# A change to a kernel

A Trainium2 kernel in raw Bass. Each change is traced through the code before it is run; then its result is given, and at the end why.

## The inputs

From the reference program:

~~~python
kernel_name = 'mk_cond_resid_d2_seqx_r2_b08f0a'
~~~

The reference program's inputs, by name, type and shape:

~~~text
x: float32 [128, 128, 512]
cond_1024: float32 [128, 512]
L0_cond_conv_b: float32 [512]
L0_cond_Wp: float32 [512, 128]
L0_cond_bp: float32 [128]
L0_cond_Ws: float32 [512, 64]
L0_cond_bs: float32 [64]
L0_cond_A_log: float32 [64]
L0_cond_dt_log: float32 [64]
L0_cond_Wo: float32 [64, 512]
L0_cond_bo: float32 [512]
L1_cond_Wx: float32 [512, 512]
L1_cond_Wh: float32 [512, 512]
L1_cond_b: float32 [512]
~~~

## The kernel

This version passes the check below. Parts that the changes do not touch are left out, as marked.

~~~python
from contextlib import ExitStack
import concourse.bass as bass
from concourse import mybir
F32 = mybir.dt.float32
F32R = mybir.dt.float32r
U32 = mybir.dt.uint32
ALU = mybir.AluOpType
ACT = mybir.ActivationFunctionType
BATCH = 128
TIME = 128
D = 512
# ... lines 12 to 30 stand in the diff
        engine.wait_ge(sem, value)
def build(nc, x_rev, x_dtb, hankel, h0_t, vectors, Wp, Ws, Wo, Wx, Wh, b, out):
    ctx = ExitStack()
    with ctx:
        def sb(stack, name, shape, dt=F32):
            return stack.enter_context(nc.sbuf_tensor(name, shape, dt))
        def sem(name):
# ... lines 38 to 109 stand in the diff
        turn_done = sem("turn_done")
        turn_copied = sem("turn_copied")
        wp_loaded = sem("wp_loaded")
        proj_done = sem("proj_done")
        proj_added = sem("proj_added")
        ident_zero = sem("ident_zero")
        ident_ready = sem("ident_ready")
        vec_loaded = sem("vec_loaded")
        ws_wo_loaded = sem("ws_wo_loaded")
        rate_step = sem("rate_step")
        rate_act = sem("rate_act")
# ... lines 121 to 136 stand in the diff
        u_done = sem("u_done")
        ulo_ready = sem("ulo_ready")
        usum_ready = sem("usum_ready")
        c_ready = sem("c_ready")
        v_ready = sem("v_ready")
        s_ready = sem("s_ready")
        y_ready = sem("y_ready")
        yhi_ready = sem("yhi_ready")
        ylo_ready = sem("ylo_ready")
        wo_done = sem("wo_done")
        x1_ready = sem("x1_ready")
        x1hi_ready = sem("x1hi_ready")
        x1lo_ready = sem("x1lo_ready")
# ... lines 150 to 153 left out
        hthi_ready = sem("hthi_ready")
        htlo_ready = sem("htlo_ready")
        out_ready = sem("out_ready")
        stored = [sem(f"stored{i}") for i in range(2)]
        def groups(engine, body):
            body(0, 0, True, False)
            body(1, 1, True, False)
            with engine.Fori(1, GROUPS // 2 - 1) as pair:
                body(2 * pair, 0, False, False)
# ... lines 163 to 202 stand in the diff
                    load_x(g + 2, par)
                for s in range(0, G, 1 if last else G):
# ... lines 205 to 211 stand in the diff
        @block.gpsimd
        def _(pool):
            nc.gpsimd.memset(ident[:], 0.0).then_inc(ident_zero, 1)
            pool.wait_ge(ident_zero, 1)
# ... lines 216 to 271 stand in the diff
                    x1_rest(g, par)
                    x_rest(g + 1, 1 - par)
            x1_rest(GROUPS - 1, 1)
        @block.scalar
        def _(act):
            nc.scalar.preload_act_table_set("natural_log_exp_and_others")
            act.wait_ge(rate_step, 1)
            nc.scalar.activation(rates_e[:], rates[:, 0:2], ACT.Exp).then_inc(rate_act, 1)
            act.wait_ge(rate_act, 1)
# ... lines 281 to 287 stand in the diff
                nc.scalar.activation(turned_slot(c, m), turn_bank(c, m)[:], ACT.Identity, bias=conv_b[:, c:c + 1])\
                  .then_inc(turn_copied, 1)
            act.wait_ge(vec_loaded, DMA)
            act.wait_ge(weights_ready, 2)
            for m in range(0, BANKS, 2):
                copy_conv(0, m)
            for c in range(KC - 1):
                for m in range(BANKS):
# ... lines 296 to 302 stand in the diff
            def tanh_c(g, par):
# ... lines 304 to 352 stand in the diff
                    act.wait_ge(zsum_ready, t + 1)
                    nc.scalar.activation(h_f[:], z_f[:], ACT.Tanh).then_inc(h_ready, 1)
                    if s == 2 and not last:
                        y_copy(g + 1)
                    act.wait_ge(ht_done, t + 1)
                    nc.scalar.copy(hT_hi[:], HB[s % 2][:].rearrange("p (c b) -> p c b", c=KC)).then_inc(hthi_ready, 1)
                    if last:
                        continue
                    if s == 0:
                        u_copy(g + 1)
                        tanh_c(g + 1, 1 - par)
                    if s == 2:
                        x1_copy(g + 1, 1 - par)
                    if s == 1 and not (isinstance(g, int) and g == GROUPS - 2):
                        split_x(g + 2, par)
# ... lines 368 to 375 stand in the diff
            dve.wait_ge(rate_act, 2)
            nc.vector.scalar_tensor_tensor(out=rates_e[:], in0=logs, scalar=0.0, in1=rates[:, 2:4], op0=ALU.max, op1=ALU.add)\
# ... lines 378 to 387 stand in the diff
            def copy_conv(c, m):
# ... lines 389 to 395 stand in the diff
                cols = bass.ts(m, 512)
                if c == 0:
                    nc.vector.tensor_scalar(bc[:, cols], proj_bank(c, m)[:], bp_c[:, m % 2:m % 2 + 1], None, ALU.add)\
                      .then_inc(proj_added, 1)
                else:
                    nc.vector.tensor_tensor(bc[:, cols], proj_bank(c, m)[:], bc[:, cols], ALU.add).then_inc(proj_added, 1)
            for m in range(1, BANKS, 2):
                copy_conv(0, m)
            for c in range(KC - 1):
                for m in range(BANKS):
                    if m % 2:
                        copy_conv(c + 1, m)
# ... lines 408 to 431 stand in the diff
                nc.vector.scalar_tensor_tensor(out=u_sum[rows, :], in0=UB[0:N, :], scalar=bs_c, in1=u_lo[:],
                                               op0=ALU.add, op1=ALU.add).then_inc(usum_ready, 1)
                dve.wait_ge(usum_ready, g + 1)
                cols = bass.ds(g * (G * BATCH), G * BATCH)
                nc.vector.tensor_tensor(v_f[N:P].rearrange("p t b -> p (t b)"), u_sum[rows, :], bc[rows, cols], ALU.mult)\
                  .then_inc(v_ready, 1)
                dve.wait_ge(v_ready, g + 1)
            def state(g, s):
                if isinstance(g, int) and g == 0 and s == 0:
                    nc.vector.tensor_copy(s_f[N:P, 0], v_f[N:P, 0]).then_inc(s_ready, 1)
                else:
                    dve.wait_ge(s_ready, G * g + s)
                    nc.vector.scalar_tensor_tensor(out=s_f[N:P, s], in0=s_f[N:P, (s - 1) % G], scalar=decay,
                                                   in1=v_f[N:P, s], op0=ALU.mult, op1=ALU.add).then_inc(s_ready, 1)
# ... lines 446 to 452 stand in the diff
                nc.vector.tensor_tensor(y_hl[0:N, :], y_f[N:P, :], f(y_hl[N:P, :]), ALU.subtract).then_inc(ylo_ready, 1)
            def x1_sum(g, par, chunks):
                if 0 in chunks:
                    if isinstance(g, int):
# ... lines 457 to 479 stand in the diff
                    turned_h = HB[s % 2][:].rearrange("p (c b) -> p c b", c=KC)
                    dve.wait_ge(z_done, t + 1)
                    nc.vector.tensor_tensor(z_f[:], ZB[s % 2][:], b_rows[:], ALU.add).then_inc(zsum_ready, 1)
                    if s == 2 and not last:
                        y_rest(g + 1)
                    dve.wait_ge(hthi_ready, t + 2)
# ... lines 486 to 492 stand in the diff
                    if s == 0:
                        u_to_v(g + 1, 1 - par)
                        state(g + 1, 0)
                        state(g + 1, 1)
                    if s == 1:
                        state(g + 1, 2)
                        state(g + 1, 3)
# ... lines 500 to 505 stand in the diff
            pe.wait_ge(ident_ready, 1)
            def convolution(c, m):
                for d in range(PER_BANK * m, PER_BANK * (m + 1)):
# ... lines 509 to 536 stand in the diff
                convolution(0, m)
            pe.wait_ge(wp_loaded, DMA)
            for c in range(KC - 1):
                for m in range(BANKS):
                    turn(c, m)
                    convolution(c + 1, m)
# ... lines 543 to 553 stand in the diff
                for k in range(KC):
                    nc.tensor.matmul(UB[:], ws_hl[:, k], x_hi[:, k], start=(k == 0), stop=False)
            def u_second(g):
                pe.wait_ge(xlo_ready, g + 1)
# ... lines 558 to 569 stand in the diff
                for k in range(KC):
                    if after is not None:
                        pe.wait_ge(x1hi_ready, after + k + 1)
                    nc.tensor.matmul(z, x1_hi[:, k, s], wx_hi[:, k], start=(k == 0), stop=False)
                    nc.tensor.matmul(z, x1_hi[:, k, s], wx_lo[:, k], start=False, stop=False)
            def z_second(s, stop=False):
                z = ZB[s % 2][:]
                for k in range(KC):
                    mm = nc.tensor.matmul(z, x1_lo[:, k, s], wx_hi[:, k], start=False, stop=stop and k == KC - 1)
                return mm
            def z_recur(t, s, stop=True):
                z = ZB[s % 2][:]
                pe.wait_ge(hthi_ready, t + 1)
                for k in range(KC):
                    nc.tensor.matmul(z, hT_hi[:, k], wh_hi[:, k], start=False, stop=False)
                    nc.tensor.matmul(z, hT_hi[:, k], wh_lo[:, k], start=False, stop=False)
                pe.wait_ge(htlo_ready, t + 1)
# ... lines 587 to 600 stand in the diff
                for s in range(G):
                    t = g * G + s
                    end = last and s == G - 1
                    ahead = (s + 1) % G
                    if not end:
                        z_first(ahead, after=KC * (g + 1) if ahead == 0 else None)
                    pe.wait_ge(h_ready, t + 1)
                    for k in range(KC):
                        mm = nc.tensor.transpose(HB[s % 2][:, bass.ts(k, P)], h_f[:, bass.ts(k, P)], ident[:])
                    mm.then_inc(ht_done, 1)
# ... lines 611 to 616 stand in the diff
                    if ahead == 0:
# ... lines 618 to 624 stand in the diff
    import numpy as np
    import concourse.bacc as bacc
    from concourse.bass_utils import run_bass_kernel_spmd
    x = np.asarray(inputs["x"])
    cond = np.asarray(inputs["cond_1024"])
    zeros = np.zeros((D, TIME - 1), cond.dtype)
    Wp, bp, bo = (np.asarray(inputs[name]) for name in ("L0_cond_Wp", "L0_cond_bp", "L0_cond_bo"))
    other = np.r_[N:P, 0:N]
    def halves(a):
        return np.concatenate([a, a], axis=0)
    arrays = {
        "x_rev": x.transpose(1, 2, 0)[::-1],
        "x_dtb": x.transpose(2, 1, 0),
        "hankel": np.concatenate([zeros, cond[::-1].T, zeros[:, :1]], axis=1).reshape(D // 2, 2, 2 * P).swapaxes(1, 2),
        "h0_t": cond.T,
        "vectors": np.concatenate([bo.reshape(KC, P).T, np.stack([bp, bp[other]], axis=1),
                                   np.stack([halves(inputs[name]) for name in
                                             ("L0_cond_bs", "L0_cond_A_log", "L0_cond_dt_log")], axis=1),
                                   np.asarray(inputs["L0_cond_conv_b"]).reshape(KC, P).T], axis=1),
        "Wp": np.concatenate([Wp, Wp[:, 0:N]], axis=1),
        "Ws": inputs["L0_cond_Ws"],
        "Wo": inputs["L0_cond_Wo"],
        "Wx": inputs["L1_cond_Wx"],
        "Wh": inputs["L1_cond_Wh"],
# ... lines 649 to 655 stand in the diff
    }
    out = nc.dram_tensor("out", (D, TIME, BATCH), F32, kind="ExternalOutput").ap()
    build(nc, **args, out=out)
    result = run_bass_kernel_spmd(nc, [arrays], core_ids=[0])
    return result.results[0]["out"].transpose(2, 1, 0)
~~~

## The check

Each version is built for the chip and then run in the instruction-level simulator with its race detector on. The run must end, and the outputs must be finite and agree with the reference within bounds. A version can fail by a data race, a semaphore race, a deadlock, NaN or inf, wrong values, a read of memory that it has not written, or a refusal by the build. The simulator fills memory that was never written with NaN and refuses most reads of bytes that still belong to an earlier tile.

## Change 1, to the kernel above

~~~diff
--- before.py
+++ after.py
@@ -12,19 +12,20 @@
 N = 64
 P = 128
 KC = D // P
-RING = 8
+RING = 4
 CH = 8
 PER_BANK = 4
 BANKS = P // PER_BANK
 G = 4
 GROUPS = TIME // G
 SOFT_SLOTS = 4
+LAST = KC - 1
 VECTORS = 2 * KC + 5
 WP = 3 * N
 SLOTS = 3
 PAIRS = BANKS // 2
 LAG = 2
-LOAD = 3 * 16
+LOAD = 2 * 16
 DMA = 16
 def wait(engine, sem, value):
     if not isinstance(value, int) or value > 0:
@@ -38,72 +39,90 @@
             return ctx.enter_context(nc.semaphore(name))
         bank = [ctx.enter_context(nc.psum_tensor(f"bank{i}", [P, 512], F32)) for i in range(8)]
         CONV = bank[0:4]
-        TURN, PROJ = bank[4:6] + bank[0:2], bank[6:8] + bank[2:4]
+        TURN, PROJ = bank[4:6], bank[6:8]
+        LAST_TURN, LAST_PROJ = bank[0:2], bank[2:4]
         ZB, HB, XB, UB = bank[0:2], bank[2:4], bank[6:8] + bank[4:6], bank[5]
+        FIRST_XB = (bank[6], bank[5], bank[6], bank[5])
         bc = sb(ctx, "bc", [P, TIME * BATCH])
         ident = sb(ctx, "ident", [P, P])
         wp = sb(ctx, "wp", [P, KC, WP])
         turned = sb(ctx, "turned", [P, SLOTS, 512])
-        ws_f = turned[:, 2, 0:KC * N].rearrange("p (c n) -> p c n", c=KC)
-        wo_f = turned[:, 1]
         vec = sb(ctx, "vec", [P, VECTORS])
         bo_c, bp_c, bs_c, logs = vec[:, 0:KC], vec[:, KC:KC + 2], vec[0:N, KC + 2:KC + 3], vec[:, KC + 3:KC + 5]
         conv_b = vec[:, KC + 5:]
         rates = sb(ctx, "rates", [P, 4])
         rates_e = sb(ctx, "rates_e", [P, 2])
         ws_hl = sb(ctx, "ws_hl", [P, KC, 2 * N], F32R)
+        wx_hi = sb(ctx, "wx_hi", [P, KC, D], F32R)
+        wh_hi = sb(ctx, "wh_hi", [P, KC, D], F32R)
+        hT_hi = sb(ctx, "hT_hi", [P, KC, BATCH], F32R)
+        with ExitStack() as unsplit:
+            wx_f = sb(unsplit, "wx_f", [P, KC, D])
+            wh_f = sb(unsplit, "wh_f", [P, KC, D])
+            h0_f = sb(unsplit, "h0_f", [P, KC, BATCH])
+            wo_f = sb(unsplit, "wo_f", [P, D])
+            ws_f = sb(unsplit, "ws_f", [P, KC, N])
+        wx_lo = sb(ctx, "wx_lo", [P, KC, D], F32R)
+        wh_lo = sb(ctx, "wh_lo", [P, KC, D], F32R)
+        hT_lo = sb(ctx, "hT_lo", [P, KC, BATCH], F32R)
+        wo_lo = sb(ctx, "wo_lo", [P, D], F32R)
         wo_hi = sb(ctx, "wo_hi", [P, D], F32R)
-        wo_lo = sb(ctx, "wo_lo", [P, D], F32R)
+        soft_kept = sb(ctx, "soft_kept", [P, SOFT_SLOTS, 512])
         with ExitStack() as first:
-            t_ring = sb(first, "t_ring", [P, RING, CH // 2, TIME, 2])
-            x_ring = sb(first, "x_ring", [P, RING, CH, BATCH])
             conv = sb(first, "conv", [P, P, P])
-        wx_hi = sb(ctx, "wx_hi", [P, KC, D], F32R)
-        wx_lo = sb(ctx, "wx_lo", [P, KC, D], F32R)
-        wh_hi = sb(ctx, "wh_hi", [P, KC, D], F32R)
-        wh_lo = sb(ctx, "wh_lo", [P, KC, D], F32R)
-        with ExitStack() as splitting:
-            w_f = sb(splitting, "w_f", [P, KC, D])
-        x_hi = sb(ctx, "x_hi", [P, KC, G, BATCH], F32R)
-        hT_hi = sb(ctx, "hT_hi", [P, KC, BATCH], F32R)
-        hT_lo = sb(ctx, "hT_lo", [P, KC, BATCH], F32R)
-        b_rows = sb(ctx, "b_rows", [P, D])
-        h0_f = sb(ctx, "h0_f", [P, KC, BATCH])
-        x_f = sb(ctx, "x_f", [P, 2, KC, G, BATCH])
-        x_lo = sb(ctx, "x_lo", [P, KC, G, BATCH], F32R)
-        x1_f = sb(ctx, "x1_f", [P, 2, KC, G, BATCH])
-        x1_hi = sb(ctx, "x1_hi", [P, KC, G, BATCH], F32R)
-        x1_lo = sb(ctx, "x1_lo", [P, KC, G, BATCH], F32R)
-        h_f = sb(ctx, "h_f", [P, D])
-        z_f = sb(ctx, "z_f", [P, D])
+            ring = sb(first, "ring", [P, RING, 2, CH * P])
+        x1_f1 = sb(ctx, "x1_f1", [P, KC, G, BATCH])
         u_lo = sb(ctx, "u_lo", [N, G * BATCH])
         u_sum = sb(ctx, "u_sum", [P, G * BATCH])
-        c_f = sb(ctx, "c_f", [P, G * BATCH])
         v_f = sb(ctx, "v_f", [P, G, BATCH])
         s_f = sb(ctx, "s_f", [P, G, BATCH])
         y_f = sb(ctx, "y_f", [P, G * BATCH])
         y_hl = sb(ctx, "y_hl", [P, G * BATCH], F32R)
-        soft = [x_f[:, 1, i].rearrange("p t b -> p (t b)") for i in range(SOFT_SLOTS)]
+        x1_f0 = sb(ctx, "x1_f0", [P, KC, G, BATCH])
+        x1_hi = sb(ctx, "x1_hi", [P, KC, G, BATCH], F32R)
+        x_f1 = sb(ctx, "x_f1", [P, KC, G, BATCH])
+        b_rows = sb(ctx, "b_rows", [P, D])
+        z_f = sb(ctx, "z_f", [P, D])
+        h_f = sb(ctx, "h_f", [P, D])
+        c_f = sb(ctx, "c_f", [P, G * BATCH])
+        with ExitStack() as gap:
+            soft_end = sb(gap, "soft_end", [P, 6, 512])
+            x1_lo = sb(gap, "x1_lo", [P, KC, G, BATCH], F32R)
+            x_f0 = sb(gap, "x_f0", [P, KC, G, BATCH])
+            x_hi = sb(gap, "x_hi", [P, KC, G, BATCH], F32R)
+            x_lo = sb(gap, "x_lo", [P, KC, G, BATCH], F32R)
+        x_f, x1_f = (x_f0, x_f1), (x1_f0, x1_f1)
+        def soft(q):
+            if q < 4 or 8 <= q < 13:
+                return x1_f1[:, q % 4].rearrange("p t b -> p (t b)")
+            return soft_kept[:, q % 4] if q < 8 else soft_end[:, q - 12]
         def rows_of_b(par):
             return slice(N, P) if par else slice(0, N)
         def rows_of_c(par):
             return rows_of_b(1 - par)
         def f(ap):
             return ap.bitcast(F32)
+        def t_part(slot):
+            return ring[:, slot, 0].rearrange("p (j l i) -> p j l i", j=CH // 2, i=2)
+        def x_part(slot):
+            return ring[:, slot, 1].rearrange("p (d b) -> p d b", d=CH)
         def conv_room(c, m):
-            if c % 2:
+            if c % 2 == 0:
                 return conv[:, bass.ts(m, PER_BANK)]
-            return conv[:, :, bass.ts(m, PER_BANK)].rearrange("p l d -> p d l")
+            return conv[:, :, bass.ts(m, PER_BANK)]
+        def conv_out(c, m):
+            if c % 2 == 0:
+                return CONV[m % 4][:].rearrange("p (d l) -> p d l", d=PER_BANK)
+            return CONV[m % 4][:].rearrange("p (d l) -> p l d", d=PER_BANK)
         def conv_at(c, t):
-            return conv[:, :, t] if c % 2 else conv[:, t]
+            return conv[:, :, t] if c % 2 == 0 else conv[:, t]
         def turn_bank(c, m):
-            return TURN[m % 4] if c == KC - 1 else TURN[m % 2]
+            return LAST_TURN[m % 2] if c == LAST else TURN[m % 2]
         def proj_bank(c, m):
-            return PROJ[m % 4] if c == KC - 1 else PROJ[m % 2]
+            return LAST_PROJ[m % 2] if c == LAST else PROJ[m % 2]
         def turned_slot(c, m):
             return turned[:, (BANKS * c + m) % SLOTS]
         ring_loaded = [sem(f"ring_loaded{i}") for i in range(RING)]
-        t_zero = sem("t_zero")
         conv_done = sem("conv_done")
         conv_copied_act = sem("conv_copied_act")
         conv_copied_dve = sem("conv_copied_dve")
@@ -121,16 +140,14 @@
         wo_scaled = sem("wo_scaled")
         wx_loaded = sem("wx_loaded")
         wh_loaded = sem("wh_loaded")
-        late_loaded = sem("late_loaded")
+        h0_loaded = sem("h0_loaded")
+        b_loaded = sem("b_loaded")
         pool_step = sem("pool_step")
         weights_ready = sem("weights_ready")
         abs_ready = sem("abs_ready")
-        abs_odd_ready = sem("abs_odd_ready")
         exp_ready = sem("exp_ready")
         ln_ready = sem("ln_ready")
-        max_ready = sem("max_ready")
         b_ready = sem("b_ready")
-        last_b_ready = sem("last_b_ready")
         x_loaded = [sem(f"x_loaded{i}") for i in range(2)]
         xhi_ready = sem("xhi_ready")
         xlo_ready = sem("xlo_ready")
@@ -163,40 +180,38 @@
                 body(2 * pair + 1, 1, False, False)
             body(GROUPS - 2, 0, False, False)
             body(GROUPS - 1, 1, False, True)
-        def toeplitz(row, column, n):
-            return bass.AP(hankel.tensor, 2 * (row + column) + n * (CH // 2 * 4 * P),
-                           [[2, N], [4 * P, CH // 2], [1, 2 * (TIME - column)]])
+        def toeplitz(n):
+            return bass.AP(hankel.tensor, n * (CH // 2 * 4 * P), [[2, P], [4 * P, CH // 2], [1, 2 * TIME]])
         block = ctx.enter_context(nc.Block())
         @block.sync
         def _(sp):
             def load_ring(n, slot):
-                for row, column in ((0, N), (N, 0)):
-                    sp.dma_start(t_ring[row:row + N, slot, :, column:, :].rearrange("p j l i -> p j (l i)"),
-                                 toeplitz(row, column, n)).then_inc(ring_loaded[slot], DMA)
-                sp.dma_start(x_ring[:, slot], x_rev[:, bass.ds(n * CH, CH), :]).then_inc(ring_loaded[slot], DMA)
+                sp.dma_start(ring[:, slot, 0].rearrange("p (j k) -> p j k", j=CH // 2), toeplitz(n)).then_inc(ring_loaded[slot], DMA)
+                sp.dma_start(x_part(slot), x_rev[:, bass.ds(n * CH, CH), :]).then_inc(ring_loaded[slot], DMA)
             for n in range(RING):
                 load_ring(n, n)
                 if n == 1:
                     sp.dma_start(vec[:], vectors).then_inc(vec_loaded, DMA)
-                    sp.dma_start(wo_f[0:N, :], Wo).then_inc(ws_wo_loaded, DMA)
-                    sp.dma_start(ws_f, Ws.rearrange("(c p) n -> p c n", p=P)).then_inc(ws_wo_loaded, DMA)
             sp.dma_start(wp[:], Wp.rearrange("(c p) n -> p c n", p=P)).then_inc(wp_loaded, DMA)
             for n in range(RING, D // CH):
                 sp.wait_ge(conv_done, CH // PER_BANK * (n - RING + 1))
                 load_ring(n, n % RING)
-            sp.wait_ge(conv_done, BANKS * KC)
-            sp.dma_start(w_f[:], Wx.rearrange("(c p) n -> p c n", p=P)).then_inc(wx_loaded, DMA)
+                if n == 20:
+                    sp.dma_start(wo_f[0:N, :], Wo).then_inc(ws_wo_loaded, DMA)
+                    sp.dma_start(ws_f[:], Ws.rearrange("(c p) n -> p c n", p=P)).then_inc(ws_wo_loaded, DMA)
+                if n == 24:
+                    sp.dma_start(wx_f[:], Wx.rearrange("(c p) n -> p c n", p=P)).then_inc(wx_loaded, DMA)
+                if n == 28:
+                    sp.dma_start(wh_f[:], Wh.rearrange("(c p) n -> p c n", p=P)).then_inc(wh_loaded, DMA)
+                    sp.dma_start(h0_f[:], h0_t.rearrange("(c p) b -> p c b", p=P)).then_inc(h0_loaded, DMA)
             def load_x(g, slot):
-                sp.dma_start(x_f[:, slot], x_dtb[:, bass.ds(g * G, G), :].rearrange("(c p) t b -> p c t b", p=P))\
+                sp.dma_start(x_f[slot][:], x_dtb[:, bass.ds(g * G, G), :].rearrange("(c p) t b -> p c t b", p=P))\
                   .then_inc(x_loaded[slot], DMA)
+            sp.wait_ge(conv_done, BANKS * KC - 4)
             load_x(0, 0)
-            sp.dma_start(b_rows[:], b.partition_broadcast(P)).then_inc(late_loaded, DMA)
-            sp.dma_start(h0_f[:], h0_t.rearrange("(c p) b -> p c b", p=P)).then_inc(late_loaded, DMA)
-            sp.wait_ge(weights_ready, 3)
-            sp.dma_start(w_f[:], Wh.rearrange("(c p) n -> p c n", p=P)).then_inc(wh_loaded, DMA)
-            sp.wait_ge(b_ready, BANKS - 2)
-            sp.wait_ge(last_b_ready, 2)
+            sp.wait_ge(turn_done, BANKS * LAST + 24)
             load_x(1, 1)
+            sp.dma_start(b_rows[:], b.partition_broadcast(P)).then_inc(b_loaded, DMA)
             def stores_and_loads(g, par, first, last):
                 if not (last or (isinstance(g, int) and g == GROUPS - 2)):
                     sp.wait_ge(x1_ready, KC * (g + 1))
@@ -205,7 +220,7 @@
                     n = 1 if last else G
                     sp.wait_ge(out_ready, G * g + s + n)
                     sp.dma_start(out[:, bass.ds(g * G + s, n), :].rearrange("(c p) t b -> p c t b", p=P),
-                                 x1_f[:, par, :, s:s + n]).then_inc(stored[par], DMA)
+                                 x1_f[par][:, :, s:s + n]).then_inc(stored[par], DMA)
             groups(sp, stores_and_loads)
             sp.wait_ge(stored[0], DMA * (GROUPS // 2))
             sp.wait_ge(stored[1], DMA * (GROUPS // 2 - 1 + G))
@@ -216,56 +231,44 @@
             nc.gpsimd.affine_select(out=ident[:], in_=ident[:], compare_op=ALU.not_equal, fill=1.0, base=0,
                                     pattern=[[-1, P]], channel_multiplier=1).then_inc(ident_ready, 1)
             pool.wait_ge(ws_wo_loaded, 2 * DMA)
-            nc.gpsimd.tensor_copy(ws_hl[:, :, 0:N], ws_f).then_inc(pool_step, 1)
+            nc.gpsimd.tensor_copy(ws_hl[:, :, 0:N], ws_f[:]).then_inc(pool_step, 1)
             pool.wait_ge(wo_scaled, 2)
-            nc.gpsimd.tensor_copy(wo_hi[:], wo_f).then_inc(pool_step, 1)
+            nc.gpsimd.tensor_copy(wo_hi[:], wo_f[:]).then_inc(pool_step, 1)
             pool.wait_ge(pool_step, 2)
-            nc.gpsimd.tensor_tensor(ws_hl[:, :, N:2 * N], ws_f, f(ws_hl[:, :, 0:N]), ALU.subtract)\
+            nc.gpsimd.tensor_tensor(ws_hl[:, :, N:2 * N], ws_f[:], f(ws_hl[:, :, 0:N]), ALU.subtract)\
               .then_inc(weights_ready, 1)
-            nc.gpsimd.tensor_tensor(wo_lo[:], wo_f, f(wo_hi[:]), ALU.subtract).then_inc(weights_ready, 1)
-            pool.wait_ge(conv_done, BANKS * KC)
+            nc.gpsimd.tensor_tensor(wo_lo[:], wo_f[:], f(wo_hi[:]), ALU.subtract).then_inc(weights_ready, 1)
             pool.wait_ge(wx_loaded, DMA)
-            nc.gpsimd.tensor_copy(wx_hi[:], w_f[:]).then_inc(pool_step, 1)
+            nc.gpsimd.tensor_copy(wx_hi[:], wx_f[:]).then_inc(pool_step, 1)
             pool.wait_ge(pool_step, 3)
-            nc.gpsimd.tensor_tensor(wx_lo[:], w_f[:], f(wx_hi[:]), ALU.subtract).then_inc(weights_ready, 1)
+            nc.gpsimd.tensor_tensor(wx_lo[:], wx_f[:], f(wx_hi[:]), ALU.subtract).then_inc(weights_ready, 1)
             pool.wait_ge(wh_loaded, DMA)
-            nc.gpsimd.tensor_copy(wh_hi[:], w_f[:]).then_inc(pool_step, 1)
+            nc.gpsimd.tensor_copy(wh_hi[:], wh_f[:]).then_inc(pool_step, 1)
             pool.wait_ge(pool_step, 4)
-            nc.gpsimd.tensor_tensor(wh_lo[:], w_f[:], f(wh_hi[:]), ALU.subtract).then_inc(weights_ready, 1)
-            pool.wait_ge(late_loaded, 2 * DMA)
+            nc.gpsimd.tensor_tensor(wh_lo[:], wh_f[:], f(wh_hi[:]), ALU.subtract).then_inc(weights_ready, 1)
+            pool.wait_ge(h0_loaded, DMA)
             nc.gpsimd.tensor_copy(hT_hi[:], h0_f[:]).then_inc(hthi_ready, 1)
-            pool.wait_ge(weights_ready, 4)
-            pool.wait_ge(x_loaded[0], DMA)
-            nc.gpsimd.tensor_copy(x_hi[:], x_f[:, 0]).then_inc(xhi_ready, 1)
             pool.wait_ge(hthi_ready, 1)
             nc.gpsimd.tensor_tensor(hT_lo[:], h0_f[:], f(hT_hi[:]), ALU.subtract).then_inc(htlo_ready, 1)
-            pool.wait_ge(turn_done, BANKS * KC)
-            def soft_max(q, par):
-                pool.wait_ge(abs_odd_ready if par else abs_ready, q + 1)
-                pool.wait_ge(max_ready if par else xlo_ready, 1)
-                v = bc[rows_of_b(par), bass.ds((2 * q + par) * 512, 512)]
-                nc.gpsimd.tensor_scalar(v, v, 0.0, None, ALU.max).then_inc(max_ready, 1)
-            def soft_sum(q, par, slot):
-                pool.wait_ge(ln_ready, q + 1)
-                pool.wait_ge(max_ready, 2)
-                wait(pool, last_b_ready, par)
-                v = bc[rows_of_b(par), bass.ds((2 * q + par) * 512, 512)]
-                nc.gpsimd.tensor_tensor(v, v, slot[rows_of_b(par), :], ALU.add).then_inc(last_b_ready, 1)
+            def split_x(g, par):
+                pool.wait_ge(x_loaded[par], DMA)
+                wait(pool, u_done, g)
+                nc.gpsimd.tensor_copy(x_hi[:], x_f[par][:]).then_inc(xhi_ready, 1)
             def x_rest(g, par):
                 pool.wait_ge(xhi_ready, g + 1)
-                nc.gpsimd.tensor_tensor(x_lo[:], x_f[:, par], f(x_hi[:]), ALU.subtract).then_inc(xlo_ready, 1)
+                nc.gpsimd.tensor_tensor(x_lo[:], x_f[par][:], f(x_hi[:]), ALU.subtract).then_inc(xlo_ready, 1)
             def x1_rest(g, par, chunks=range(KC)):
                 for c in chunks:
                     pool.wait_ge(x1hi_ready, KC * g + c + 1)
-                    nc.gpsimd.tensor_tensor(x1_lo[:, c], x1_f[:, par, c], f(x1_hi[:, c]), ALU.subtract)\
+                    nc.gpsimd.tensor_tensor(x1_lo[:, c], x1_f[par][:, c], f(x1_hi[:, c]), ALU.subtract)\
                       .then_inc(x1lo_ready, 1)
+            pool.wait_ge(conv_done, BANKS * KC - 2)
+            split_x(0, 0)
+            pool.wait_ge(conv_done, BANKS * KC)
             x_rest(0, 0)
-            for par in range(2):
-                soft_max(PAIRS - 1, par)
-            for par in range(2):
-                soft_sum(PAIRS - 1, par, soft[(PAIRS - 1) % SOFT_SLOTS])
-            pool.wait_ge(last_b_ready, 2)
-            x1_rest(0, 0, range(KC // 2, KC))
+            x1_rest(0, 0)
+            split_x(1, 1)
+            pool.wait_ge(abs_ready, BANKS - 1)
             x_rest(1, 1)
             with pool.Fori(0, GROUPS // 2 - 1) as pair:
                 for g, par in ((2 * pair + 1, 1), (2 * pair + 2, 0)):
@@ -281,7 +284,7 @@
             nc.scalar.activation(rates[:, 2:4], rates_e[:], ACT.Ln, bias=1.0).then_inc(rate_act, 1)
             def copy_conv(c, m):
                 act.wait_ge(conv_done, BANKS * c + m + 1)
-                nc.scalar.copy(conv_room(c, m), CONV[m % 4][:].rearrange("p (d l) -> p d l", d=PER_BANK))\
+                nc.scalar.copy(conv_room(c, m), conv_out(c, m))\
                   .then_inc(conv_copied_act, 1)
             def copy_turned(c, m):
                 act.wait_ge(turn_done, BANKS * c + m + 1)
@@ -296,7 +299,7 @@
                     copy_turned(c, m)
                     if m % 2 == 0:
                         copy_conv(c + 1, m)
-            nc.scalar.preload_act_table_set("natural_log_exp_and_others")
+            nc.scalar.preload_act_table_set("exp_and_others")
             def u_copy(g):
                 act.wait_ge(u_done, g + 1)
                 nc.scalar.copy(u_lo[:], UB[N:P, :]).then_inc(ulo_ready, 1)
@@ -304,49 +307,45 @@
                 wait(act, y_ready, g)
                 cols = bass.ds(g * (G * BATCH), G * BATCH)
                 nc.scalar.activation(c_f[N:P, :], bc[rows_of_c(par), cols], ACT.Tanh).then_inc(c_ready, 1)
-            def soft_abs_odd(q, slot):
-                n = 2 * q + 1
-                act.wait_ge(proj_added, BANKS * (KC - 1) + n + 1)
-                nc.scalar.activation(slot[N:P, :], bc[N:P, bass.ds(n * 512, 512)], ACT.Abs).then_inc(abs_odd_ready, 1)
-            def soft_exp(q, slot):
-                act.wait_ge(abs_ready, q + 1)
-                act.wait_ge(abs_odd_ready, q + 1)
-                nc.scalar.activation(slot, slot, ACT.Exp, scale=-1.0).then_inc(exp_ready, 1)
-            def soft_ln(q, slot):
+            def soft_exp(q):
+                act.wait_ge(abs_ready, 2 * q + 2)
+                nc.scalar.activation(soft(q), soft(q), ACT.Exp, scale=-1.0).then_inc(exp_ready, 1)
+            def soft_ln(q):
                 act.wait_ge(exp_ready, q + 1)
-                nc.scalar.activation(slot, slot, ACT.Ln, bias=1.0).then_inc(ln_ready, 1)
-            for q in range(PAIRS):
-                copy_turned(KC - 1, 2 * q)
-                if q > 2:
-                    soft_exp(q - 3, soft[(q - 3) % SOFT_SLOTS])
-                copy_turned(KC - 1, 2 * q + 1)
-                if q > 2:
-                    soft_ln(q - 3, soft[(q - 3) % SOFT_SLOTS])
-                if q > 1:
-                    soft_abs_odd(q - 2, soft[(q - 2) % SOFT_SLOTS])
-            for q in range(PAIRS - 3, PAIRS):
-                if q == PAIRS - 1:
-                    u_copy(0)
-                soft_exp(q, soft[q % SOFT_SLOTS])
-                soft_ln(q, soft[q % SOFT_SLOTS])
-                if q < PAIRS - 1:
-                    soft_abs_odd(q + 1, soft[(q + 1) % SOFT_SLOTS])
+                nc.scalar.activation(soft(q), soft(q), ACT.Ln, bias=1.0).then_inc(ln_ready, 1)
             def split_x(g, par):
                 act.wait_ge(x_loaded[par], DMA * ((g - par) // 2 + 1) if isinstance(g, int) else (g - par) * (DMA // 2) + DMA)
                 wait(act, u_done, g)
-                nc.scalar.copy(x_hi[:], x_f[:, par]).then_inc(xhi_ready, 1)
+                nc.scalar.copy(x_hi[:], x_f[par][:]).then_inc(xhi_ready, 1)
             def y_copy(g):
                 act.wait_ge(y_ready, g + 1)
                 wait(act, wo_done, KC * g)
                 nc.scalar.copy(y_hl[N:P, :], y_f[N:P, :]).then_inc(yhi_ready, 1)
-            def x1_copy(g, par):
-                for c in range(KC):
+            def x1_copy(g, par, chunks=range(KC)):
+                for c in chunks:
                     act.wait_ge(x1_ready, KC * g + c + 1)
-                    nc.scalar.copy(x1_hi[:, c], x1_f[:, par, c]).then_inc(x1hi_ready, 1)
-            tanh_c(0, 0)
-            y_copy(0)
-            x1_copy(0, 0)
-            split_x(1, 1)
+                    nc.scalar.copy(x1_hi[:, c], x1_f[par][:, c]).then_inc(x1hi_ready, 1)
+            for m in range(BANKS):
+                copy_turned(LAST, m)
+                if m == 3:
+                    act.wait_ge(proj_added, BANKS * LAST + 1)
+                    c_0 = bc[rows_of_c(0), 0:G * BATCH]
+                    nc.scalar.activation(c_0, c_0, ACT.Tanh).then_inc(c_ready, 1)
+                    nc.scalar.preload_act_table_set("natural_log_exp_and_others")
+                if m >= 5 and m % 2:
+                    soft_exp((m - 5) // 2)
+                if m >= 6 and m % 2 == 0:
+                    soft_ln((m - 6) // 2)
+                if m == 10:
+                    u_copy(0)
+                if m == 18:
+                    y_copy(0)
+                if m in (23, 24, 27, 28):
+                    x1_copy(0, 0, ((23, 24, 27, 28).index(m),))
+            soft_ln(PAIRS - 3)
+            for q in range(PAIRS - 2, PAIRS):
+                soft_exp(q)
+                soft_ln(q)
             def steps(g, par, first, last):
                 for s in range(G):
                     t = g * G + s
@@ -368,8 +367,6 @@
             groups(act, steps)
         @block.vector
         def _(dve):
-            for slot in range(RING):
-                nc.vector.memset(t_ring[0:N, slot, :, 0:N, :], 0.0).then_inc(t_zero, 1)
             dve.wait_ge(vec_loaded, DMA)
             nc.vector.scalar_tensor_tensor(out=rates[:, 0:2], in0=logs, scalar=-1.0, in1=logs, op0=ALU.mult, op1=ALU.min)\
               .then_inc(rate_step, 1)
@@ -378,10 +375,6 @@
               .then_inc(rate_step, 1)
             dve.wait_ge(rate_step, 2)
             nc.vector.tensor_tensor(rates[:, 0:1], rates_e[:, 0:1], rates_e[:, 1:2], ALU.mult).then_inc(rate_step, 1)
-            dve.wait_ge(ws_wo_loaded, 2 * DMA)
-            nc.vector.tensor_scalar(wo_f[N:P, :], wo_f[0:N, :], rates_e[0:N, 1:2], None, ALU.mult).then_inc(wo_scaled, 1)
-            dve.wait_ge(wo_scaled, 1)
-            nc.vector.tensor_scalar(wo_f[0:N, :], wo_f[0:N, :], rates_e[0:N, 1:2], None, ALU.mult).then_inc(wo_scaled, 1)
             dve.wait_ge(rate_step, 3)
             nc.vector.tensor_scalar(rates[:, 1:2], rates[:, 0:1], -1.0, 1.0, ALU.mult, ALU.add).then_inc(rate_step, 1)
             decay = rates[N:P, 1:2]
@@ -389,7 +382,7 @@
                 dve.wait_ge(conv_done, BANKS * c + m + 1)
                 if c > 0:
                     dve.wait_ge(turn_done, BANKS * (c - 1) + m + 1)
-                nc.vector.tensor_copy(conv_room(c, m), CONV[m % 4][:].rearrange("p (d l) -> p d l", d=PER_BANK))\
+                nc.vector.tensor_copy(conv_room(c, m), conv_out(c, m))\
                   .then_inc(conv_copied_dve, 1)
             def add_proj(c, m):
                 dve.wait_ge(proj_done, BANKS * c + m + 1)
@@ -408,24 +401,24 @@
                     if m > 0:
                         add_proj(c, m - 1)
                 add_proj(c, BANKS - 1)
-            def soft_abs_even(q, slot):
-                n = 2 * q
-                dve.wait_ge(proj_added, BANKS * (KC - 1) + n + 1)
-                nc.vector.tensor_scalar(slot[0:N, :].bitcast(U32), bc[0:N, bass.ds(n * 512, 512)].bitcast(U32),
+                if c == 1:
+                    dve.wait_ge(ws_wo_loaded, 2 * DMA)
+                    nc.vector.tensor_scalar(wo_f[N:P, :], wo_f[0:N, :], rates_e[0:N, 1:2], None, ALU.mult)\
+                      .then_inc(wo_scaled, 1)
+                    dve.wait_ge(wo_scaled, 1)
+                    nc.vector.tensor_scalar(wo_f[0:N, :], wo_f[0:N, :], rates_e[0:N, 1:2], None, ALU.mult)\
+                      .then_inc(wo_scaled, 1)
+            def soft_abs(m):
+                dve.wait_ge(proj_added, BANKS * LAST + m + 1)
+                rows = rows_of_b(m % 2)
+                nc.vector.tensor_scalar(soft(m // 2)[rows, :].bitcast(U32), bc[rows, bass.ts(m, 512)].bitcast(U32),
                                         0x7fffffff, None, ALU.bitwise_and).then_inc(abs_ready, 1)
-            def soft_sum(q, par, slot):
-                dve.wait_ge(ln_ready, q + 1)
-                rows = rows_of_b(par)
-                v = bc[rows, bass.ds((2 * q + par) * 512, 512)]
-                nc.vector.scalar_tensor_tensor(out=v, in0=v, scalar=0.0, in1=slot[rows, :], op0=ALU.max, op1=ALU.add)\
+            def soft_sum(m):
+                dve.wait_ge(ln_ready, m // 2 + 1)
+                rows = rows_of_b(m % 2)
+                v = bc[rows, bass.ts(m, 512)]
+                nc.vector.scalar_tensor_tensor(out=v, in0=v, scalar=0.0, in1=soft(m // 2)[rows, :], op0=ALU.max, op1=ALU.add)\
                   .then_inc(b_ready, 1)
-            for q in range(PAIRS):
-                for par in range(2):
-                    add_proj(KC - 1, 2 * q + par)
-                    if par == 0:
-                        soft_abs_even(q, soft[q % SOFT_SLOTS])
-                    if q > 1:
-                        soft_sum(q - 2, par, soft[(q - 2) % SOFT_SLOTS])
             def u_to_v(g, par):
                 dve.wait_ge(ulo_ready, g + 1)
                 rows = rows_of_b(par)
@@ -446,7 +439,8 @@
             def state_to_y(g):
                 dve.wait_ge(s_ready, G * (g + 1))
                 dve.wait_ge(c_ready, g + 1)
-                nc.vector.tensor_tensor(y_f[N:P, :], s_f[N:P].rearrange("p t b -> p (t b)"), c_f[N:P, :], ALU.mult)\
+                c = bc[rows_of_c(0), 0:G * BATCH] if isinstance(g, int) and g == 0 else c_f[N:P, :]
+                nc.vector.tensor_tensor(y_f[N:P, :], s_f[N:P].rearrange("p t b -> p (t b)"), c, ALU.mult)\
                   .then_inc(y_ready, 1)
             def y_rest(g):
                 dve.wait_ge(yhi_ready, g + 1)
@@ -457,23 +451,34 @@
                         wait(dve, stored[par], DMA * ((g - par) // 2))
                     else:
                         dve.wait_ge(stored[par], (g - par) * (DMA // 2))
+                banks = FIRST_XB if isinstance(g, int) and g == 0 else XB
                 for c in chunks:
                     dve.wait_ge(wo_done, KC * g + c + 1)
-                    nc.vector.scalar_tensor_tensor(out=x1_f[:, par, c].rearrange("p t b -> p (t b)"), in0=XB[c][:],
+                    nc.vector.scalar_tensor_tensor(out=x1_f[par][:, c].rearrange("p t b -> p (t b)"), in0=banks[c][:],
                                                    scalar=bo_c[:, c:c + 1],
-                                                   in1=x_f[:, par, c].rearrange("p t b -> p (t b)"),
+                                                   in1=x_f[par][:, c].rearrange("p t b -> p (t b)"),
                                                    op0=ALU.add, op1=ALU.add).then_inc(x1_ready, 1)
-            u_to_v(0, 0)
-            for s in range(G):
-                state(0, s)
-            state_to_y(0)
-            soft_sum(PAIRS - 2, 0, soft[(PAIRS - 2) % SOFT_SLOTS])
-            y_rest(0)
-            soft_sum(PAIRS - 2, 1, soft[(PAIRS - 2) % SOFT_SLOTS])
-            x1_sum(0, 0, range(KC))
-            for c in range(KC // 2):
-                dve.wait_ge(x1hi_ready, c + 1)
-                nc.vector.tensor_tensor(x1_lo[:, c], x1_f[:, 0, c], f(x1_hi[:, c]), ALU.subtract).then_inc(x1lo_ready, 1)
+            summed = {6: 0, 7: 1, 8: 2, 9: 3, 13: 4, 14: 5, 16: 6, 18: 7, 22: 16, 23: 17,
+                      26: 18, 27: 19, 28: 20, 29: 21, 30: 22, 31: 23}
+            kept = ((24, 25), (8, 9), (10, 11), (12, 13), (14, 15), (26, 27), (28, 29), (30, 31))
+            for m in range(BANKS):
+                add_proj(LAST, m)
+                soft_abs(m)
+                if m in summed:
+                    soft_sum(summed[m])
+                if m == 10:
+                    dve.wait_ge(b_ready, 1)
+                    u_to_v(0, 0)
+                if m in (11, 12):
+                    state(0, 2 * (m - 11))
+                    state(0, 2 * (m - 11) + 1)
+                if m == 15:
+                    state_to_y(0)
+                if m == 17:
+                    y_rest(0)
+                if m in (20, 21, 24, 25):
+                    x1_sum(0, 0, ((20, 21, 24, 25).index(m),))
+            dve.wait_ge(b_loaded, DMA)
             def steps(g, par, first, last):
                 for s in range(G):
                     t = g * G + s
@@ -486,7 +491,7 @@
                     nc.vector.tensor_tensor(hT_lo[:], turned_h, f(hT_hi[:]), ALU.subtract).then_inc(htlo_ready, 1)
                     if s == 2 and not last:
                         x1_sum(g + 1, 1 - par, range(0, 2))
-                    nc.vector.tensor_tensor(x1_f[:, par, :, s, :], turned_h, x1_f[:, par, :, s, :], ALU.add)\
+                    nc.vector.tensor_tensor(x1_f[par][:, :, s, :], turned_h, x1_f[par][:, :, s, :], ALU.add)\
                       .then_inc(out_ready, 1)
                     if last:
                         continue
@@ -500,6 +505,9 @@
                         state_to_y(g + 1)
                     if s == 2:
                         x1_sum(g + 1, 1 - par, range(2, KC))
+                    if first and t:
+                        for m in kept[t - 1]:
+                            soft_sum(m)
             groups(dve, steps)
         @block.tensor
         def _(pe):
@@ -509,28 +517,26 @@
                     n = P // CH * c + d // CH
                     slot = n % RING
                     if d % CH == 0:
-                        if c == 0:
-                            pe.wait_ge(t_zero, slot + 1)
                         pe.wait_ge(ring_loaded[slot], LOAD * (n // RING + 1))
                     if d % PER_BANK == 0 and m >= 4:
                         if m % 2 == 0:
                             pe.wait_ge(conv_copied_act, BANKS // 2 * c + (m - 4) // 2 + 1)
                         else:
                             pe.wait_ge(conv_copied_dve, BANKS // 2 * c + (m - 4) // 2 + 1)
-                    mm = nc.tensor.matmul(CONV[m % 4][:, bass.ts(d % PER_BANK, TIME)], x_ring[:, slot, d % CH],
-                                          t_ring[:, slot, d % CH // 2, :, d % 2], start=True, stop=True)
+                    mm = nc.tensor.matmul(CONV[m % 4][:, bass.ts(d % PER_BANK, TIME)], x_part(slot)[:, d % CH],
+                                          t_part(slot)[:, d % CH // 2, :, d % 2], start=True, stop=True)
                 mm.then_inc(conv_done, 1)
             def turn(c, m):
                 if m == 0:
                     pe.wait_ge(conv_copied_act, BANKS // 2 * (c + 1))
                     pe.wait_ge(conv_copied_dve, BANKS // 2 * (c + 1))
+                wait(pe, turn_copied, BANKS * c + m - 1)
                 for i in range(PER_BANK):
                     mm = nc.tensor.transpose(turn_bank(c, m)[:, bass.ts(i, P)], conv_at(c, m * PER_BANK + i), ident[:])
                 mm.then_inc(turn_done, 1)
             def project(c, n):
                 pe.wait_ge(turn_copied, BANKS * c + n + 1)
-                freed = n - 3 if c == KC - 1 and n >= 2 else n - 1
-                wait(pe, proj_added, BANKS * c + freed)
+                wait(pe, proj_added, BANKS * c + n - 1)
                 nc.tensor.matmul(proj_bank(c, n)[:], wp[:, c, n % 2 * N:n % 2 * N + P], turned_slot(c, n), start=True, stop=True)\
                   .then_inc(proj_done, 1)
             for m in range(BANKS):
@@ -543,11 +549,6 @@
                     if m > 0:
                         project(c, m - 1)
                 project(c, BANKS - 1)
-            for m in range(BANKS + LAG):
-                if m < BANKS:
-                    turn(KC - 1, m)
-                if m >= LAG:
-                    project(KC - 1, m - LAG)
             def u_first(g):
                 pe.wait_ge(xhi_ready, g + 1)
                 wait(pe, x1_ready, KC * g)
@@ -558,12 +559,12 @@
                 for k in range(KC):
                     mm = nc.tensor.matmul(UB[:], ws_hl[:, k], x_lo[:, k], start=False, stop=(k == KC - 1))
                 mm.then_inc(u_done, 1)
-            def wo_product(g):
+            def wo_product(g, banks, chunks):
                 pe.wait_ge(yhi_ready, g + 1)
                 pe.wait_ge(ylo_ready, g + 1)
-                for c in range(KC):
-                    nc.tensor.matmul(XB[c][:], wo_hi[:, bass.ts(c, P)], y_hl[:], start=True, stop=False)
-                    nc.tensor.matmul(XB[c][:], wo_lo[:, bass.ts(c, P)], y_hl[:], start=False, stop=True)\
+                for c in chunks:
+                    nc.tensor.matmul(banks[c][:], wo_hi[:, bass.ts(c, P)], y_hl[:], start=True, stop=False)
+                    nc.tensor.matmul(banks[c][:], wo_lo[:, bass.ts(c, P)], y_hl[:], start=False, stop=True)\
                       .then_inc(wo_done, 1)
             def z_first(s, after=None):
                 z = ZB[s % 2][:]
@@ -587,14 +588,25 @@
                 for k in range(KC):
                     mm = nc.tensor.matmul(z, hT_lo[:, k], wh_hi[:, k], start=False, stop=stop and k == KC - 1)
                 return mm
-            pe.wait_ge(weights_ready, 2)
-            u_first(0)
-            u_second(0)
-            wo_product(0)
-            pe.wait_ge(weights_ready, 4)
-            z_first(0, after=0)
+            for m in range(BANKS + LAG):
+                if m < BANKS:
+                    turn(LAST, m)
+                if m == 8:
+                    pe.wait_ge(weights_ready, 2)
+                    u_first(0)
+                    u_second(0)
+                if m >= LAG:
+                    project(LAST, m - LAG)
+                if m == 20:
+                    wo_product(0, FIRST_XB, range(0, 2))
+                if m == 24:
+                    pe.wait_ge(x1_ready, 2)
+                    wo_product(0, FIRST_XB, range(2, KC))
+                if m == BANKS:
+                    pe.wait_ge(weights_ready, 4)
+                    pe.wait_ge(turn_copied, BANKS * KC)
+                    z_first(0, after=0)
             z_recur(0, 0, stop=False)
-            u_first(1)
             pe.wait_ge(x1lo_ready, KC)
             z_second(0, stop=True).then_inc(z_done, 1)
             def steps(g, par, first, last):
@@ -611,6 +623,8 @@
                     if end:
                         continue
                     if s == 0 and not last:
+                        if first and par == 0:
+                            u_first(1)
                         u_second(g + 1)
                     if s == 3 and not (isinstance(g, int) and g == GROUPS - 2):
                         u_first(g + 2)
@@ -618,7 +632,7 @@
                         pe.wait_ge(x1lo_ready, KC * (g + 2))
                     z_second(ahead)
                     if s == 2 and not last:
-                        wo_product(g + 1)
+                        wo_product(g + 1, XB, range(KC))
                     z_recur(t + 1, ahead).then_inc(z_done, 1)
             groups(pe, steps)
 def kernel(**inputs):
@@ -649,7 +663,7 @@
         "b": inputs["L1_cond_b"],
     }
     arrays = {name: np.ascontiguousarray(a) for name, a in arrays.items()}
-    nc = bacc.Bacc("TRN2", target_bir_lowering=False, num_devices=1)
+    nc = bacc.Bacc("TRN2", target_bir_lowering=False, num_devices=1, dynamic_dma_scratch_size=4096)
     args = {
         name: nc.dram_tensor(name, a.shape, mybir.dt.from_np(a.dtype), kind="ExternalInput").ap()
         for name, a in arrays.items()
~~~

### Trace

1. Diff inventory.
- Constants: RING 8→4, LOAD 3→2 DMAs, LAST=3.
- PSUM: separate LAST_TURN (banks 0,1), LAST_PROJ (2,3) and FIRST_XB (6,5,6,5).
- SBUF: `wx_f`, `wh_f`, `h0_f`, `wo_f`, `ws_f` in scope `unsplit`, freed before `wx_lo`, `wh_lo`, `hT_lo`, `wo_lo`, `wo_hi`. `conv` and `ring` in `first`, freed before the working tensors. `soft(q)` is rerouted.
- `conv_room`, `conv_out`, `conv_at` swap orientation.
- SP: one Toeplitz DMA per chunk, weight loads at n=20, 24, 28, `load_x` at conv_done 124.
- Pool: weight splits read the new tensors, `split_x` added, soft work removed.
- ACT and DVE: last-chunk loops interleave softplus with group 0; some sums (`kept`) move into steps.
- PE: the last chunk carries u, wo and z_first of group 0.
- Build: DMA scratch 4096.

2. Space. Bytes per partition: bc 65536, ident 512, wp 3072, turned 6144, vec/rates/rates_e 76, ws_hl 2048, wx_hi+wh_hi+hT_hi 18432, the lo tensors with wo_hi 22528, soft_kept 8192: 126540. `first` is 65536+32768=98304. The later tensors are 53248 up to c_f, then 12288+4·8192=45056, also 98304. Total 224844, about 224896 if the three small ones round to 32. With 229376 active minus the 4096 scratch that the new argument requests, 225280 remain. It fits.

3. Toeplitz. Do rows read past the Hankel row or lose the zeros? The offset tops at 2·127+255=509 of 512, and `zeros` supplies the part of the triangle that the memset used to clear, so dropping `t_zero` leaves no unwritten byte. Two DMAs of 16 match LOAD=32.

4. Ring overlays. The later tensors end exactly at the ring: x1_lo on slot 0, x_f0 slot 1, x_hi slot 2, x_lo slot 3. Is `load_x(0,0)` at conv_done 124 early? Slot 1 last holds n=61, whose banks finish at 124. x_hi needs n=62, done at 126, and Pool waits 128−2. x_lo waits 128. All closed by counts.

5. Conv overlays. For c=3 `conv_at` is `conv[:, t]`, so turn m reads bytes 2048m to 2048m+2047. x_f1 sits at 36864–45056 (m 18–21) and b_rows is m 22; the SP wait `BANKS * LAST + 24` covers both. soft(0) writes m=0's bytes after proj 0. soft(13) writes row 27 after proj_added of m=26; project(26) is issued after turn(28), and the Trainium skill's tensor engine page says matmuls complete in program order. Closed.

6. Softplus slots. q=8 reuses slot 0 at m=16, after sums 0,1 at DVE m=6,7. q=12 uses it at m=24, after sums 16,17 at m=22,23. q=12's own sums come at t=1 through `kept[0]`, before x1_sum(1,...) writes x1_f1 at t=2. Sums for q=4..7 stay in soft_kept. Closed.

7. PSUM. u at PE m=8 uses bank 5, no longer a turn bank. FIRST_XB chunk 1 reuses bank 5 only after yhi/ylo, which follow the reads of UB. Chunks 2,3 wait `x1_ready, 2`. z_first at m=32 writes bank 0 after turn_copied 128. Turn(LAST,0) waits for all conv copies. No open conflict appears.

8. Possible cycle. PE m=24 waits x1_ready 2, which DVE gives at m=21 after project(21), issued by PE at m=23. ACT m=18 needs y_ready, from DVE m=15, project(15) at PE m=17. ACT m=27 needs x1_ready 3 from DVE m=24, project(24) at PE m=26. DVE m=22 needs ln_ready 9, given by ACT m=22. Each looks back, so nothing closes a cycle.

9. Weight overlays. `unsplit` order is wx_f 8192, wh_f 8192, h0_f 2048, wo_f 2048, ws_f 1024. After the scope ends the same room goes to wx_lo 8192, wh_lo 8192, hT_lo 2048, wo_lo 2048, wo_hi 2048. Offsets from the base: wo_lo at 18432 equals wo_f; wo_hi at 20480 equals the start of ws_f, and its first 1024 bytes cover all of ws_f. The in-place pairs (wx_lo over wx_f, wh_lo, hT_lo, wo_lo) read and write the same element in one subtraction. Is the fifth pair also harmless?

10. Pool order, as printed:
`tensor_copy(ws_hl[:, :, 0:N], ws_f[:])`, wait wo_scaled 2, `tensor_copy(wo_hi[:], wo_f[:])`, wait pool_step 2, then `tensor_tensor(ws_hl[:, :, N:2 * N], ws_f[:], f(ws_hl[:, :, 0:N]), ALU.subtract)`.
The wo_hi copy lands on ws_f before the last line reads ws_f. The wait on pool_step 2 guarantees it has landed. So on a chip the low half becomes wo_hi's first 256 columns minus the rounded Ws, instead of Ws minus its rounding. Before the change ws_f and wo_f lay in `turned` slots 2 and 1, apart from wo_hi, and this order was safe.

11. Effect. `u_second`/`u_first` give UB rows 0:64 = x·Ws_hi and rows 64:128 = x·low; `u_sum` adds both with the bias. The sum is x times the scaled Wo entries, not Ws, plus bias. All are finite: wo_f's upper rows were written by DVE (wo_scaled 1) and its lower rows by DMA. Every group's v, s, y, x1 and the output inherit it.

12. Could the detector speak first? The wo_hi write follows the first copy's read of ws_f on Pool with no pool_step 1 wait. Both touch the same partitions, and the Trainium skill's GPSIMD page warns about different cores' partitions; each core takes its own share in order. The later read waits for the write. A report is possible here but not evident.

13. Forecast. The clobbered ws_f is certain on every schedule, ordered by the waits, and on a chip yields finite wrong u. The rest of the overlays trace closed. Wrong values are expected, with a race report on the same bytes as the lesser chance.

Verdict before the run: it gives wrong values (chance of passing: 9 in 100).

### Result

The version deadlocked.

~~~text
DeadlockException: Deadlock detected!
simulate(): machine quiescent with 59 timeline(s) still parked — deadlock:
  core 0 I-1168: parked on SemWait { wait: SyncWait { sync_type: semaphore, id: 104, ant_name: Some("conv_done"), wait_mode: sem_ge_imm, wait_value: Some(6), wait_reg: None }, receive_overhead_ns: 7 }
  core 0 I-2096: parked on SemWait { wait: SyncWait { sync_type: semaphore, id: 105, ant_name: Some("conv_copied_act"), wait_mode: sem_ge_imm, wait_value: Some(1), wait_reg: None }, receive_overhead_ns: 29 }
[cut]
~~~

## Trying a fix

The message is cut. PE likely holds the `conv_copied_act` wait for 1, at `m` = 4. The `conv_done` wait for 6 fits SP at `n` = 6 and DVE at `m` = 5. ACT owes that first copy but stands at the unchanged `act.wait_ge(weights_ready, 2)`. Pool cannot give it: the new `if n == 20` puts the Ws and Wo loads behind `conv_done` 34, and the new `if c == 1` puts the scaling later still. The wait guarded the old weights in `turned`, and PE has its own before `u_first(0)`, so it can go rather than the late loads. Two hidden faults need mending. Steps 9 and 10 found `wo_hi` over `ws_f`; the subtraction must precede that copy. `kept` has eight entries, but `first` holds only for `t` up to 7, so `kept[t - 1]` never sums 30 and 31.

~~~diff
--- before.py
+++ after.py
@@ -233,9 +233,11 @@
             pool.wait_ge(ws_wo_loaded, 2 * DMA)
             nc.gpsimd.tensor_copy(ws_hl[:, :, 0:N], ws_f[:]).then_inc(pool_step, 1)
+            pool.wait_ge(pool_step, 1)
+            nc.gpsimd.tensor_tensor(ws_hl[:, :, N:2 * N], ws_f[:], f(ws_hl[:, :, 0:N]), ALU.subtract)\
+              .then_inc(weights_ready, 1)
             pool.wait_ge(wo_scaled, 2)
+            pool.wait_ge(weights_ready, 1)
             nc.gpsimd.tensor_copy(wo_hi[:], wo_f[:]).then_inc(pool_step, 1)
             pool.wait_ge(pool_step, 2)
-            nc.gpsimd.tensor_tensor(ws_hl[:, :, N:2 * N], ws_f[:], f(ws_hl[:, :, 0:N]), ALU.subtract)\
-              .then_inc(weights_ready, 1)
             nc.gpsimd.tensor_tensor(wo_lo[:], wo_f[:], f(wo_hi[:]), ALU.subtract).then_inc(weights_ready, 1)
             pool.wait_ge(wx_loaded, DMA)
@@ -292,5 +294,4 @@
                   .then_inc(turn_copied, 1)
             act.wait_ge(vec_loaded, DMA)
-            act.wait_ge(weights_ready, 2)
             for m in range(0, BANKS, 2):
                 copy_conv(0, m)
@@ -506,6 +507,6 @@
                     if s == 2:
                         x1_sum(g + 1, 1 - par, range(2, KC))
-                    if first and t:
-                        for m in kept[t - 1]:
+                    if first:
+                        for m in kept[t]:
                             soft_sum(m)
             groups(dve, steps)
~~~

ACT then starts its copies after `vec_loaded`, so PE passes bank 4 and SP reaches `n` = 20. The low half of Ws is formed before `wo_hi` lands, with both counts unchanged. `kept[t]` uses all eight entries at `t` 0 to 7, and 24 and 25 still precede `x1_sum(1, ...)` at `t` = 2. The new order adds no cycle by the counts. The remaining risk is a race in the many overlays, which the deadlock kept from being run. Chance of passing: 77 in 100.

The patched version passed the check.

The run confirms that the build ends with matching outputs (not run on a chip). The patch cures the deadlock by dropping a wait whose purpose had gone, and keeps the late loads. The Pool and `kept` hunks were not run alone, so neither is proven singly. They put the low half of Ws ahead of the `wo_hi` copy and move the kept sums one step earlier. Loading and scaling early again would also break the cycle, but would give up the late loads.

## Why change 1 failed

A wait may ask only for work that does not itself need what stands behind that wait in its queue. Before the change the loads were issued at `n == 1` and the scaling preceded DVE's copies, so ACT's wait could be met. These are real engine and DMA waits, so a chip would hang too.

By the code, two more rules were broken. The bytes of a tensor that are still to be read may be written over only after their last read, or in place by the elementwise instruction that makes it, as `wo_lo` over `wo_f` is; `ws_f` and `wo_f` used to lie in `turned`, apart from `wo_hi`. And each entry of a table of postponed work needs a step that reaches it; before the change no sums were postponed into the steps.

The trace in hindsight. Step 8 looked for cycles only inside the last chunk, so its "nothing closes a cycle" does not hold for the whole kernel, and no step visited `act.wait_ge(weights_ready, 2)`, printed just above ACT's chunk-0 copies. Step 1 noted the loads at n=20 without asking who waits for them early. Putting their threshold beside that ACT wait would have shown the stop.

Steps 9 to 11 found a separate overlay fault that the layout supports, but no run reached it. Step 13's "certain on every schedule" and its forecast of wrong values were false, since Pool stays at its `ws_wo_loaded` wait. The patched version lacks that overlay fault.

Step 6 checked `kept[0]` but not the last entry, so its "Closed" does not hold for the whole table. `first and t` holds for t = 1 to 7, so `kept[6]` was the last used. That would leave b blocks 30 and 31 without their softplus sum (not run alone); the patched version starts the table at t = 0.

To carry over. When a change postpones a load or a scaling step, find every wait on its semaphores, unchanged lines included, and check that the new issue point does not depend on work queued behind such a wait.
